# A change to a kernel

A Trainium2 kernel in raw Bass. Each change is traced through the code before it is run; then its result is given, and at the end why.

## The inputs

The reference program's inputs, by name, type and shape:

~~~text
x: float32 [16, 128, 256]
ctx_2048: float32 [16, 128, 256]
pos_BxS2: int32 [16, 128]
itok_BxS_4096_4607: int32 [16, 128]
L0_attn_wq: float32 [256, 256]
L0_attn_bq: float32 [256]
L0_attn_wk: float32 [256, 256]
L0_attn_bk: float32 [256]
L0_attn_wv: float32 [256, 256]
L0_attn_bv: float32 [256]
L0_attn_wo: float32 [256, 256]
L0_attn_bo: float32 [256]
L0_xattn_ssm_kernel: float32 [16, 256]
L0_xattn_D: float32 [16]
L0_ffn_gate_w: float32 [8, 256]
L0_ffn_w13: float32 [8, 512, 256]
L0_ffn_w2: float32 [8, 256, 256]
L0_ffn_sw1: float32 [256, 256]
L0_ffn_sw2: float32 [256, 256]
L0_ffn_sw3: float32 [256, 256]
L0_ffn_expert_bias: float32 [8]
L1_attn_Wq: float32 [256, 256]
L1_attn_Wk: float32 [256, 256]
L1_attn_Wv: float32 [256, 256]
L1_attn_Wo: float32 [256, 256]
L1_xattn_Wq: float32 [2048, 256]
L1_xattn_Wk: float32 [512, 256]
L1_xattn_Wv: float32 [512, 256]
L1_xattn_Wo: float32 [256, 2048]
L1_xattn_q_norm_w: float32 [128]
L1_xattn_k_norm_w: float32 [128]
L1_ffn_gate_w: float32 [16, 256]
L1_ffn_expert_gate_up: float32 [16, 352, 256]
L1_ffn_expert_down: float32 [16, 256, 176]
L1_ffn_shared_gate_up: float32 [1408, 256]
L1_ffn_shared_down: float32 [256, 704]
L1_ffn_shared_gate_vec: float32 [1, 256]
~~~

## The kernel

This version passes the check below. Parts that the changes do not touch are left out, as marked.

~~~python
from contextlib import ExitStack
import numpy as np
import concourse.bass as bass
from concourse import mybir
F32 = mybir.dt.float32
BF16 = mybir.dt.bfloat16
I32 = mybir.dt.int32
U32 = mybir.dt.uint32
ALU = mybir.AluOpType
ACT = mybir.ActivationFunctionType
AX = mybir.AxisListType
P = 128
NB = 16
D = 256
KC = D // P
NH = 16
LN_EPS = 1e-5
class Chain:
    def __init__(self, eng, sem, per, first=0):
        self.eng, self.sem, self.per, self.first = eng, sem, per, first
    def start(self, rnd):
        self.base, self.n = self.first + rnd * self.per, 0
    def link(self, ins):
        self.n += 1
        ins.then_inc(self.sem, 1)
        self.eng.wait_ge(self.sem, self.base + self.n)
    def end(self):
        assert self.n == self.per, (self.n, self.per)
# ... lines 29 to 36 left out
def each(eng, body, n=NB):
# ... lines 38 to 50 left out
def count(value):
    return max(value, 0) if isinstance(value, int) else value
def bcast(ap, n):
    return ap.unsqueeze(2).to_broadcast([ap.shape[0], ap.shape[1], n])
# ... lines 55 to 60 left out
    HD = D // NH
    X, ident = g["X"], g["ident"]
# ... lines 63 to 66 left out
        w = {k: sb(k, [P, KC, D]) for k in ("wq", "wk", "wv", "wo")}
# ... lines 68 to 71 left out
        xs = sb("xs", [P, D])
        xT = sb("xT", [P, KC, P])
        qT = sb("qT", [P, KC, P])
# ... lines 75 to 77 left out
        prob = sb("prob", [P, NH, P])
# ... lines 79 to 82 left out
        oT = sb("oT", [P, KC, P])
# ... lines 84 to 86 left out
        ps_s = ps("ps_s", [P, 4, 4, P])
# ... lines 88 to 91 left out
        ps_o = ps("ps_o", [P, 2, D])
        loaded, xs_in = sem("loaded"), sem("xs_in")
        xT_done, xT_in = sem("xT_done"), sem("xT_in")
        qk_done, v_done, q_in, k_in, v_in = sem("qk_done"), sem("v_done"), sem("q_in"), sem("k_in"), sem("v_in")
        s_done, s_read, s_ready, p_ready = sem("s_done"), sem("s_read"), sem("s_ready"), sem("p_ready")
        pT_done, pT_in, pv_done, o_ready = sem("pT_done"), sem("pT_in"), sem("pv_done"), sem("o_ready")
        oT_done, oT_in, y_done, y_read = sem("oT_done"), sem("oT_in"), sem("y_done"), sem("y_read")
        ve_ready, rstd_ready, xn_ready, x_out = sem("ve_ready"), sem("rstd_ready"), sem("xn_ready"), sem("x_out")
        nT_done, nT_in, ones_set = sem("nT_done"), sem("nT_in"), sem("ones_set")
        dfront, dback, fence = sem("dve_front"), sem("dve_back"), sem("fence")
# ... lines 102 to 114 left out
                def row(b):
                    sp.wait_ge(xT_done, b)
                    sp.dma_start(xs[:], X[:, b, :]).then_inc(xs_in, 16)
# ... lines 118 to 138 left out
                        m = nc.tensor.matmul(ps_xv[:, 1, :], xT[:, kc, :], w["wv"][:, kc, :],
                                             start=kc == 0, stop=kc == KC - 1)
# ... lines 141 to 287 left out
                def row(b):
                    pool.wait_ge(ve_ready, b + 1)
                    nc.gpsimd.tensor_tensor(rstd[:, 0:1], ve[:, 0:1], g["mhalf"][:, 0:1], ALU.pow).then_inc(rstd_ready, 1)
                each(pool, row)
def conv_stage(nc, g, ctxT_dram, kern_dram, d_dram):
    H, I = 16, 8
    N = I * I * NB
    X, ident, QT = g["X"], g["ident"], g["QT"]
# ... lines 296 to 312 left out
        kv_ready, y_done, y_read, out_ready = sem("kv_ready"), sem("y_done"), sem("y_read"), sem("out_ready")
        os_in, oT_done, res_in = sem("os_in"), sem("oT_done"), sem("res_in")
        ve_ready, rstd_ready, x_out, chain = sem("ve_ready"), sem("rstd_ready"), sem("x_out"), sem("dve_steps")
        fence = sem("fence")
# ... lines 317 to 343 left out
                def row(b):
                    pool.wait_ge(ve_ready, b + 1)
                    nc.gpsimd.tensor_tensor(rstd[:, 0:1], ve[:, 0:1], g["mhalf"][:, 0:1], ALU.pow).then_inc(rstd_ready, 1)
# ... lines 347 to 363 left out
                def row(b):
                    pe.wait_ge(os_in, b + 1)
                    pe.wait_ge(res_in, b)
                    for c in range(KC):
                        m = nc.tensor.transpose(yT.rearrange("p c i j b -> p (c i j b)")[:, c * P:(c + 1) * P], os_[:, c, :], ident[:])
                    m.then_inc(oT_done, 1)
# ... lines 370 to 373 left out
                def row(b):
                    act.wait_ge(oT_done, b)
                    nc.scalar.copy(os_[:], outT[:, :, :, b]).then_inc(os_in, 1)
# ... lines 377 to 399 left out
                def row(b):
                    cr.start(b)
                    dve.wait_ge(oT_done, b + 1)
                    nc.vector.tensor_tensor(res[:], yT.rearrange("p c i j b -> p (c i j b)")[:, 0:D], X[:, b, :],
                                            ALU.add).then_inc(res_in, 1)
                    dve.wait_ge(res_in, b + 1)
                    layer_norm_stats(nc, cr.link, res[:], stats, mv, ve, fence).then_inc(ve_ready, 1)
                    dve.wait_ge(rstd_ready, b + 1)
                    nc.vector.tensor_scalar(X[:, b, :], res[:], mv[:, 0:1], rstd[:, 0:1], ALU.subtract,
                                            ALU.mult).then_inc(x_out, 1)
                    dve.wait_ge(x_out, b + 1)
# ... lines 411 to 414 left out
    link(nc.vector.tensor_reduce(amax, v, AX.X, ALU.max, apply_absolute_value=True))
# ... lines 416 to 424 left out
def quantise_weights(nc, g, w13_dram, w2_dram, w13q, w2q):
    G, E, BL = 4, 8, 32
    NBL = G * D // BL
    with ExitStack() as ctx:
        sb = lambda n, s, dt=F32: ctx.enter_context(nc.sbuf_tensor(f"wq_{n}", s, dt))
        sem = stage_semaphores(nc, ctx, "wq")
# ... lines 431 to 434 left out
        scale, inv = ([sb(f"{n}{u}", [P, NBL]) for u in range(2)] for n in ("scale", "inv"))
        pt = [ctx.enter_context(nc.psum_tensor(f"wq_pt{u}", [P, 8, P], BF16)) for u in range(2)]
        v_in = [sem(f"v_in{u}") for u in range(2)]
        q_ready, t_done, t_in = sem("q_ready"), sem("t_done"), sem("t_in")
# ... lines 439 to 522 left out
def moe_mx_stage(nc, g, t, w13q, w2q):
    E, K, BL, F = 8, 2, 32, D
    X, ident, ident_b = g["X"], g["ident"], g["ident_b"]
    with ExitStack() as ctx:
        sb = lambda n, s, dt=F32: ctx.enter_context(nc.sbuf_tensor(f"mx_{n}", s, dt))
        sem = stage_semaphores(nc, ctx, "mx")
        ps = lambda n, s, dt=F32: ctx.enter_context(nc.psum_tensor(f"mx_{n}", s, dt))
        gw, sw13, sw2 = sb("gw", [P, KC, E]), sb("sw13", [P, KC, 2 * F]), sb("sw2", [P, F // P, D])
        ebias = sb("ebias", [P, E])
        xs, xT = sb("xs", [P, D]), sb("xT", [P, KC, P])
# ... lines 533 to 553 left out
        S = {n: sem(n) for n in (
            "loaded", "xs_in", "xT_done", "xT_in", "gate_done", "tanh_ready", "route_ready", "sh_done", "shs_ready", "sh_ready",
            "xq_ready", "dg_ready", "xe_done", "xe_in", "shT_done", "shT_in", "h_done", "silu_ready", "hv_ready", "hq_ready",
            "qT_done", "qT_in", "y_done", "y_read", "ve_ready", "rstd_ready", "x_out", "fence", "dve_front", "dve_back",
            "xinv_ready", "xscaled", "xrounded", "hinv_ready", "hscaled", "hrounded", "xv_ready")}
        blocks = lambda a: a.rearrange("p e (n k) -> p (e n) k", k=BL)
        with nc.Block() as block:
# ... lines 561 to 565 left out
                def row(b):
                    sp.wait_ge(S["xT_done"], b)
                    sp.wait_ge(S["xv_ready"], b)
                    sp.dma_start(xs[:], X[:, b, :]).then_inc(S["xs_in"], 16)
                each(sp, row)
            @block.tensor
            def _(pe):
                pe.wait_ge(S["loaded"], 64)
                def front(b):
# ... lines 575 to 587 left out
                def back(b):
# ... lines 589 to 629 left out
            def _(act):
                def front(b):
                    act.wait_ge(S["xT_done"], b + 1)
                    act.wait_ge(S["sh_done"], b)
                    nc.scalar.copy(xT[:], ps_t[:, 0, :].rearrange("p (c s) -> p c s", c=KC)).then_inc(S["xT_in"], 1)
                    act.wait_ge(S["gate_done"], b + 1)
                    act.wait_ge(S["route_ready"], b)
                    nc.scalar.activation(th[:], ps_t[:, 1, 0:E], ACT.Tanh, scale=0.5).then_inc(S["tanh_ready"], 1)
                    act.wait_ge(S["sh_done"], b + 1)
                    act.wait_ge(S["sh_ready"], b)
                    nc.scalar.activation(sl[:], ps_sh[:, 0:F], ACT.Silu).then_inc(S["shs_ready"], 1)
                def back(b):
# ... lines 642 to 658 left out
            def _(dve):
                dve.wait_ge(S["loaded"], 64)
                cf = Chain(dve, S["dve_front"], 17)
                cb = Chain(dve, S["dve_back"], 2 + 2 * 6)
                def front(b):
# ... lines 664 to 668 left out
                    nc.vector.sem_inc(S["fence"], 1)
                    cf.link(nc.vector.max(m8[:], ch8[:]))
                    nc.vector.sem_inc(S["fence"], 1)
# ... lines 672 to 696 left out
                def back(b):
# ... lines 698 to 710 left out
                    nc.vector.tensor_tensor(res[:], ps_qf[:, 1, :], X[:, b, :], ALU.add).then_inc(S["y_read"], 1)
                    dve.wait_ge(S["y_read"], b + 1)
                    layer_norm_stats(nc, cb.link, res[:], stats, mv, ve, S["fence"]).then_inc(S["ve_ready"], 1)
                    dve.wait_ge(S["rstd_ready"], b + 1)
                    nc.vector.tensor_scalar(X[:, b, :], res[:], mv[:, 0:1], rstd[:, 0:1], ALU.subtract,
                                            ALU.mult).then_inc(S["x_out"], 1)
                    dve.wait_ge(S["x_out"], b + 1)
# ... lines 718 to 720 left out
            def _(pool):
                def front(b):
                    pool.wait_ge(S["xv_ready"], b + 1)
                    pool.wait_ge(S["xe_done"], KC * b)
                    for k in range(K):
                        m = nc.gpsimd.tensor_tensor(dg[:, k], ident_b[:, :].unsqueeze(1).to_broadcast([P, E, P]),
                                                    bcast(oh[:, k, :], P), ALU.mult)
                    m.then_inc(S["dg_ready"], 1)
                    pool.wait_ge(S["xinv_ready"], b + 1)
                    nc.gpsimd.tensor_tensor(blocks(xv), blocks(xv), bcast(xinv[:, :], BL), ALU.mult).then_inc(S["xscaled"], 1)
                    pool.wait_ge(S["xrounded"], b + 1)
                    nc.gpsimd.tensor_tensor(blocks(xq), blocks(xv), bcast(xscale[:, :], BL), ALU.mult).then_inc(S["xq_ready"], 1)
                def back(b):
                    for half in range(2):
                        hvh, hqh = blocks(hv[:, 4 * half:4 * half + 4, :]), blocks(hq[:, 4 * half:4 * half + 4, :])
                        pool.wait_ge(S["hinv_ready"], 2 * b + half + 1)
                        nc.gpsimd.tensor_tensor(hvh, hvh, bcast(hinv[:, half], BL), ALU.mult).then_inc(S["hscaled"], 1)
                        pool.wait_ge(S["hrounded"], 2 * b + half + 1)
                        pool.wait_ge(S["qT_done"], count(2 * b + half - 1))
                        nc.gpsimd.tensor_tensor(hqh, hvh, bcast(hscale[:, half], BL), ALU.mult).then_inc(S["hq_ready"], 1)
                    pool.wait_ge(S["ve_ready"], b + 1)
                    nc.gpsimd.tensor_tensor(rstd[:, 0:1], ve[:, 0:1], g["mhalf"][:, 0:1], ALU.pow).then_inc(S["rstd_ready"], 1)
                rounds(pool, front, back)
def rounds2(eng, front, back):
    front(0, 0)
    front(1, 1)
    back(0, 0)
    with eng.Fori(1, NB // 2) as k:
        front(2 * k, 0)
        back(2 * k - 1, 1)
# ... lines 751 to 756 stand in the diff
def rope_tables(nc, g, pos_dram, cos_t, sin_t):
    HF = RHD // 2
    N = NB * 2
    with ExitStack() as ctx:
        sb = lambda n, s, dt=F32: ctx.enter_context(nc.sbuf_tensor(f"rt_{n}", s, dt))
        sem = stage_semaphores(nc, ctx, "rt")
        pos, posf, freq = sb("pos", [P, N], I32), sb("posf", [P, N]), sb("freq", [P, HF])
        ang, turns, arg = sb("ang", [P, N, HF]), sb("turns", [P, N, HF]), sb("arg", [P, N, HF])
        loaded, steps, arg_ready, sin_ready = sem("loaded"), sem("steps"), sem("arg_ready"), sem("sin_ready")
        with nc.Block() as block:
            @block.sync
            def _(sp):
                sp.dma_start(pos[:], pos_dram).then_inc(loaded, 16)
                sp.dma_start(freq[:], g["freq_dram"]).then_inc(loaded, 16)
            @block.vector
            def _(dve):
                dve.wait_ge(loaded, 32)
                ch = Chain(dve, steps, 2 + 2 * 6 + 1)
                ch.start(0)
                ch.link(nc.vector.tensor_copy(posf[:], pos[:]))
                ch.link(nc.vector.tensor_tensor(ang[:], bcast(posf[:, :], HF), freq[:, :].unsqueeze(1).to_broadcast([P, N, HF]), ALU.mult))
                for i, (quarter, shift) in enumerate(((0.0, 0.0), (0.25, np.pi / 2))):
                    ch.link(nc.vector.tensor_scalar(turns[:], ang[:], 1 / (2 * np.pi), quarter, ALU.mult, ALU.add))
                    ch.link(nc.vector.tensor_scalar(turns[:], turns[:], NEAREST, NEAREST, ALU.add, ALU.subtract))
                    dve.wait_ge(sin_ready, i)
                    ch.link(nc.vector.scalar_tensor_tensor(arg[:], turns[:], -TWO_PI[0], ang[:], ALU.mult, ALU.add))
                    ch.link(nc.vector.scalar_tensor_tensor(arg[:], turns[:], -TWO_PI[1], arg[:], ALU.mult, ALU.add))
# ... lines 784 to 794 left out
def cross_stage(nc, g, t, cos_t, sin_t):
    H, KH, HD, HF = 16, 4, RHD, RHD // 2
    REP, NG, NT, NP_ = H // KH, KH, 2, H // 2
    EPS, SCALE = 1e-6, float(np.float32(1.0) / np.sqrt(np.float32(HD)))
    X, ident = g["X"], g["ident"]
    with ExitStack() as ctx:
        sb = lambda n, s, dt=F32: ctx.enter_context(nc.sbuf_tensor(f"x_{n}", s, dt))
        ps = lambda n, s, dt=F32: ctx.enter_context(nc.psum_tensor(f"x_{n}", s, dt))
        two = lambda n, s: [sb(f"{n}{u}", s) for u in range(2)]
        wq, wk, wv, wo = sb("wq", [P, KC, H * HD]), sb("wk", [P, KC, KH * HD]), sb("wv", [P, KC, KH * HD]), sb("wo", [P, H, D])
        nw, ns = sb("nw", [P, 2, HD]), sb("ns", [P, 2, HD])
        xs, xT, cT = sb("xs", [P, D]), sb("xT", [P, KC, P]), sb("cT", [P, KC, P])
        tabs = sb("tabs", [P, 3, 2, HD])
        sqk, sqq = two("sqk", [P, KH, HD]), two("sqq", [P, REP, HD])
        own, other = two("own", [P, REP, HD]), two("other", [P, REP, HD])
        ssk, rk = two("ssk", [P, KH]), two("rk", [P, KH])
        kr = two("kr", [P, KH, HD])
        qr = sb("qr", [P, NG, REP, HD])
        ssq, rq = sb("ssq", [P, H]), sb("rq", [P, H])
        rs = two("rs", [P, H])
        qT, kT, v = two("qT", [P, NG, REP, P]), two("kT", [P, KH, NT, P]), two("v", [P, NT, KH * HD])
        mx, nb, sums, rsum = sb("mx", [P, H]), sb("nb", [P, H]), sb("sums", [P, H]), sb("rsum", [P, H])
        prob = two("prob", [P, 2, NT * P])
        pT = two("pT", [P, NT, REP, P])
        oT = sb("oT", [P, H, P])
        res = sb("res", [P, D])
        stats, mv, ve, rstd = sb("stats", [P, 6]), sb("mv", [P, 2]), sb("ve", [P, 1]), sb("rstd", [P, 1])
        F = [ps(f"F{i}", [P, REP, P]) for i in range(4)]
        ps_s = [ps(f"s{i}", [P, 2, NT * P]) for i in range(2)]
        ps_p = ps("p", [P, NT, 2, P])
        ps_o = ps("o", [P, REP, P])
        QBANK = (2, 3, 0, 1)
        sem = stage_semaphores(nc, ctx, "x")
        S = {n: sem(n) for n in (
# ... lines 829 to 835 stand in the diff
            def _(sp):
                for dst, k in ((wq, "wq"), (wk, "wk"), (wv, "wv"), (wo, "wo")):
                    sp.dma_start(dst[:], t["L1_xattn_" + k]).then_inc(S["loaded"], 16)
                sp.dma_start(nw.rearrange("p a d -> p (a d)"), t["L1_xattn_nw"].to_broadcast([P, 2 * HD])).then_inc(S["loaded"], 16)
                def row(b):
                    sp.wait_ge(S["xT_done"], b)
                    sp.dma_start(xs[:], X[:, b, :]).then_inc(S["xs_in"], 16)
                    sp.wait_ge(S["v_done"], 2 * b)
                    sp.dma_start(cT[:], t["ctxT_rows"][b] if isinstance(b, int) else
                                 t["ctxT_rows"][bass.ds(b, 1)].rearrange("a p c s -> p (a c) s")).then_inc(S["cT_in"], 16)
                each(sp, row)
            @block.tensor
            def _(pe):
                pe.wait_ge(S["loaded"], LOADED)
                def project(bank, x, w):
                    for kc in range(KC):
# ... lines 852 to 977 stand in the diff
                    for lo, hi in ((0, HF), (HF, 0)):
# ... lines 979 to 1025 stand in the diff
                    layer_norm_stats(nc, cb.link, res[:], stats, mv, ve, S["fence"]).then_inc(S["ve_ready"], 1)
                    dve.wait_ge(S["rstd_ready"], b + 1)
                    nc.vector.tensor_scalar(X[:, b, :], res[:], mv[:, 0:1], rstd[:, 0:1], ALU.subtract,
# ... lines 1029 to 1066 stand in the diff
def router(nc, g, gate_dram, cw):
    Q = 4
    X, ident = g["X"], g["ident"]
    with ExitStack() as ctx:
        sb = lambda n, s, dt=F32: ctx.enter_context(nc.sbuf_tensor(f"r_{n}", s, dt))
        sem = stage_semaphores(nc, ctx, "r")
        gw = sb("gw", [P, KC, RE + 1])
        xs, xT = sb("xs", [P, Q, D]), sb("xT", [P, Q, KC, P])
        lg, mx, th = sb("lg", [P, NB, RE]), sb("mx", [P, NB]), sb("th", [P, NB, 1])
        pr, sums = sb("pr", [P, NB, RE]), sb("sums", [P, NB])
        m8, idx, idxf = sb("m8", [P, NB, 8]), sb("idx", [P, NB, 8], U32), sb("idxf", [P, NB, 8])
        oh, chosen = sb("oh", [P, NB, RE]), sb("chosen", [P, NB, RE])
        psx = ctx.enter_context(nc.psum_tensor("r_psx", [P, Q, KC, P], F32))
        psl = ctx.enter_context(nc.psum_tensor("r_psl", [P, NB, RE + 1], F32))
        loaded, xs_in, xT_done, xT_in, l_done = sem("loaded"), sem("xs_in"), sem("xT_done"), sem("xT_in"), sem("l_done")
        lg_ready, exp_ready, steps = sem("lg_ready"), sem("exp_ready"), sem("steps")
        with nc.Block() as block:
            @block.sync
            def _(sp):
                sp.dma_start(gw[:], gate_dram).then_inc(loaded, 16)
                def quad(i):
                    sp.wait_ge(xT_done, i)
                    sp.dma_start(xs[:], X[:, bass.ds(Q * i, Q), :]).then_inc(xs_in, 16)
                each(sp, quad, NB // Q)
            @block.tensor
            def _(pe):
                pe.wait_ge(loaded, 16)
                def quad(i):
                    pe.wait_ge(xs_in, 16 * i + 16)
# ... lines 1096 to 1098 left out
                    m.then_inc(xT_done, 1)
                    pe.wait_ge(xT_in, i + 1)
# ... lines 1101 to 1146 left out
def moe_stage(nc, g, wgu_dram, wd_dram, cw):
    E = RE + SE
# ... lines 1149 to 1151 left out
    NG = NCH // 4
    X, ident = g["X"], g["ident"]
    with ExitStack() as ctx:
        sb = lambda n, s, dt=F32: ctx.enter_context(nc.sbuf_tensor(f"m_{n}", s, dt))
        ps = lambda n, s: ctx.enter_context(nc.psum_tensor(f"m_{n}", s, F32))
        sem = stage_semaphores(nc, ctx, "m")
        wgu, wd = sb("wgu", [P, KC, E, 2 * FI]), sb("wd", [P, NCH, D])
        xs = sb("xs", [P, D])
        xT = [sb(f"xT{u}", [P, KC, P]) for u in range(2)]
# ... lines 1161 to 1171 left out
        S = {n: sem(n) for n in ("xs_in", "xT_done", "xT_in", "h_done", "silu_ready", "h_ready", "hT_done", "hT_in", "y_done",
                                 "y_read", "ve_ready", "rstd_ready", "x_out", "fence", "dve_back")}
        last_of = [min(E - 1, (min(HID, (j + 1) * 4 * P) - 1) // FI) for j in range(NG)]
        with nc.Block() as block:
            @block.sync
            def _(sp):
# ... lines 1178 to 1181 left out
                def row(b):
                    sp.wait_ge(S["xT_done"], b)
                    sp.dma_start(xs[:], X[:, b, :]).then_inc(S["xs_in"], 16)
                each(sp, row)
            @block.tensor
            def _(pe):
                def front(b, u):
                    pe.wait_ge(S["xs_in"], 16 * b + 16)
                    pe.wait_ge(S["xT_in"], b)
                    for c in range(KC):
                        m = nc.tensor.transpose(ps_x[:, c, :], xs[:, c * P:(c + 1) * P], ident[:])
                    m.then_inc(S["xT_done"], 1)
# ... lines 1194 to 1213 left out
                def back(b, u):
# ... lines 1215 to 1235 left out
            def _(act):
                def front(b, u):
                    act.wait_ge(S["xT_done"], b + 1)
                    act.wait_ge(S["h_done"], count(E * (b - 1)))
                    nc.scalar.copy(xT[u][:], ps_x[:]).then_inc(S["xT_in"], 1)
# ... lines 1241 to 1265 left out
                def front(b, u):
                    pass
# ... lines 1268 to 1275 left out
                    nc.vector.tensor_tensor(res[:], ps_y[:], X[:, b, :], ALU.add).then_inc(S["y_read"], 1)
# ... lines 1277 to 1286 left out
                def row(b):
                    pool.wait_ge(S["ve_ready"], b + 1)
                    nc.gpsimd.tensor_tensor(rstd[:, 0:1], ve[:, 0:1], g["mhalf"][:, 0:1], ALU.pow).then_inc(S["rstd_ready"], 1)
                each(pool, row)
def build(nc, t, out):
    with ExitStack() as ctx:
# ... lines 1293 to 1311 left out
        with nc.sbuf_tensor("QT", [P, KC, P, NB], F32) as QT:
# ... lines 1313 to 1317 left out
        if STAGES >= 3:
            with nc.sbuf_tensor("w13q", [P, 8, KC, 2 * D], BF16) as w13q, nc.sbuf_tensor("w2q", [P, 8, KC, D], BF16) as w2q:
# ... lines 1320 to 1323 left out
        if STAGES >= 5:
            with nc.sbuf_tensor("cos_t", [P, NB, 2, RHD // 2], F32) as cos_t, nc.sbuf_tensor("sin_t", [P, NB, 2, RHD // 2], F32) as sin_t:
                rope_tables(nc, g, t["pos"], cos_t, sin_t)
                cross_stage(nc, g, t, cos_t, sin_t)
        if STAGES >= 6:
            with nc.sbuf_tensor("cw", [P, NB, RE + SE], F32) as cw:
# ... lines 1330 to 1391 left out
~~~

## The check

Each version is built for the chip and then run in the instruction-level simulator with its race detector on. The run must end, and the outputs must be finite and agree with the reference within bounds. A version can fail by a data race, a semaphore race, a deadlock, NaN or inf, wrong values, a read of memory that it has not written, or a refusal by the build. The simulator fills memory that was never written with NaN and refuses most reads of bytes that still belong to an earlier tile.

## Change 1, to the kernel above

~~~diff
--- before.py
+++ after.py
@@ -751,6 +751,25 @@
         front(2 * k + 1, 1)
         back(2 * k, 0)
     back(NB - 1, 1)
+def woven(eng, front, ahead, step, last, n=8):
+    def row(b, u, more=True):
+        for i in range(n):
+            if i + 1 < n:
+                ahead(b, u, i + 1)
+            if more:
+                front(b + 1, 1 - u, i)
+            step(b, u, i)
+        if more:
+            ahead(b + 1, 1 - u, 0)
+        last(b, u)
+    for i in range(n):
+        front(0, 0, i)
+    ahead(0, 0, 0)
+    row(0, 0)
+    with eng.Fori(0, NB // 2 - 1) as k:
+        row(2 * k + 1, 1)
+        row(2 * k + 2, 0)
+    row(NB - 1, 1, more=False)
 TWO_PI = (6.28125, 0.0019350051879882812, 3.0199159819304e-07)
 NEAREST = 1.5 * 2.0 ** 23
 RHD = 128
@@ -829,7 +848,7 @@
             "loaded", "xs_in", "cT_in", "xT_done", "xT_in", "k_done", "v_done", "v_in", "q_done", "ksq_ready", "qsq_ready",
             "k_parts", "k_mean", "q_parts", "k_ready", "kT_done", "kT_in", "q_ready", "qT_done", "qT_in", "q_mean", "rq_ready", "rs_ready",
             "tabs_ready", "s_done", "nb_ready", "exp_ready", "p_ready", "pT_done", "pT_in", "pv_done", "oT_in", "y_done", "y_read",
-            "ve_ready", "rstd_ready", "x_out", "fence", "dve_front", "dve_back", "pool_front", "ns_ready", "kadd")}
+            "ve_ready", "rstd_ready", "x_out", "fence", "max_ready", "dve_back", "pool_front", "ns_ready", "kadd")}
         LOADED = 16 * 5
         with nc.Block() as block:
             @block.sync
@@ -852,126 +871,152 @@
                         m = nc.tensor.matmul(F[bank].rearrange("p r d -> p (r d)"), x[:, kc, :], w[:, kc, :],
                                              start=kc == 0, stop=kc == KC - 1)
                     return m
-                def front(b, u):
-                    pe.wait_ge(S["xs_in"], 16 * b + 16)
-                    pe.wait_ge(S["qT_in"], NG * b)
-                    for c in range(KC):
-                        m = nc.tensor.transpose(F[0][:, c, :], xs[:, c * P:(c + 1) * P], ident[:])
-                    m.then_inc(S["xT_done"], 1)
-                    pe.wait_ge(S["xT_in"], b + 1)
-                    pe.wait_ge(S["cT_in"], 16 * b + 16)
-                    project(0, cT, wk).then_inc(S["k_done"], 1)
-                    project(1, xT, wk).then_inc(S["k_done"], 1)
-                    project(2, cT, wv).then_inc(S["v_done"], 1)
-                    project(3, xT, wv).then_inc(S["v_done"], 1)
-                    for j in range(NG):
-                        if j < 2:
+                def keys_transposed(b, i):
+                    pe.wait_ge(S["k_ready"], NT * b + i + 1)
+                    for h in range(KH):
+                        m = nc.tensor.transpose(F[i][:, h, :], kr[i][:, h, :], ident[:])
+                    m.then_inc(S["kT_done"], 1)
+                def queries(j):
+                    project(QBANK[j], xT, wq[:, :, j * REP * HD:(j + 1) * REP * HD]).then_inc(S["q_done"], 1)
+                def queries_transposed(b, j):
+                    pe.wait_ge(S["q_ready"], NG * b + j + 1)
+                    for h in range(REP):
+                        m = nc.tensor.transpose(F[QBANK[j]][:, h, :], qr[:, j, h, :], ident[:])
+                    m.then_inc(S["qT_done"], 1)
+                def front(b, u, i):
+                    if i == 0:
+                        pe.wait_ge(S["xs_in"], 16 * b + 16)
+                        pe.wait_ge(S["qT_in"], NG * b)
+                        for c in range(KC):
+                            m = nc.tensor.transpose(F[0][:, c, :], xs[:, c * P:(c + 1) * P], ident[:])
+                        m.then_inc(S["xT_done"], 1)
+                    if i == 1:
+                        pe.wait_ge(S["xT_in"], b + 1)
+                        pe.wait_ge(S["cT_in"], 16 * b + 16)
+                        project(0, cT, wk).then_inc(S["k_done"], 1)
+                        project(1, xT, wk).then_inc(S["k_done"], 1)
+                    if i == 2:
+                        project(2, cT, wv).then_inc(S["v_done"], 1)
+                        project(3, xT, wv).then_inc(S["v_done"], 1)
+                    if i == 3:
+                        for j in range(2):
                             pe.wait_ge(S["v_in"], NT * b + j + 1)
-                        else:
-                            i = j - 2
-                            pe.wait_ge(S["k_ready"], NT * b + i + 1)
-                            for h in range(KH):
-                                m = nc.tensor.transpose(F[i][:, h, :], kr[i][:, h, :], ident[:])
-                            m.then_inc(S["kT_done"], 1)
-                            pe.wait_ge(S["kT_in"], NT * b + i + 1)
-                        project(QBANK[j], xT, wq[:, :, j * REP * HD:(j + 1) * REP * HD]).then_inc(S["q_done"], 1)
-                    for j in range(NG):
-                        pe.wait_ge(S["q_ready"], NG * b + j + 1)
-                        for h in range(REP):
-                            m = nc.tensor.transpose(F[QBANK[j]][:, h, :], qr[:, j, h, :], ident[:])
-                        m.then_inc(S["qT_done"], 1)
-                def back(b, u):
-                    def scores(i):
-                        if i % 2 == 0:
-                            pe.wait_ge(S["qT_in"], NG * b + i // 2 + 1)
-                        pe.wait_ge(S["exp_ready"], count(NP_ * b + i - 1))
-                        for e in range(2):
-                            h = 2 * i + e
-                            m = nc.tensor.matmul(ps_s[i % 2][:, e, :], qT[u][:, h // REP, h % REP, :],
-                                                 kT[u][:, h // REP].rearrange("p t s -> p (t s)"), start=True, stop=True)
-                        m.then_inc(S["s_done"], 1)
-                    scores(0)
-                    for i in range(NP_):
-                        if i + 1 < NP_:
-                            scores(i + 1)
-                        pe.wait_ge(S["p_ready"], NP_ * b + i + 1)
-                        pe.wait_ge(S["pT_in"], NP_ * b + i)
-                        for e in range(2):
-                            for kt in range(NT):
-                                m = nc.tensor.transpose(ps_p[:, kt, e, :], prob[i % 2][:, e, kt * P:(kt + 1) * P], ident[:])
-                        m.then_inc(S["pT_done"], 1)
-                        if i % 2 == 1:
-                            j = i // 2
-                            pe.wait_ge(S["pT_in"], NP_ * b + i + 1)
-                            pe.wait_ge(S["oT_in"], NG * b + j)
-                            if j == 0:
-                                pe.wait_ge(S["y_read"], b)
-                            for kt in range(NT):
-                                m = nc.tensor.matmul(ps_o.rearrange("p r d -> p (r d)"), v[u][:, kt, j * HD:(j + 1) * HD],
-                                                     pT[j % 2][:, kt].rearrange("p r s -> p (r s)"), start=kt == 0, stop=kt == NT - 1)
-                            m.then_inc(S["pv_done"], 1)
+                            queries(j)
+                    if i == 4:
+                        for t_ in range(NT):
+                            keys_transposed(b, t_)
+                        pe.wait_ge(S["kT_in"], NT * b + 1)
+                        queries(2)
+                    if i == 5:
+                        pe.wait_ge(S["kT_in"], NT * b + 2)
+                        queries(3)
+                        queries_transposed(b, 0)
+                    if i == 6:
+                        queries_transposed(b, 1)
+                        queries_transposed(b, 2)
+                    if i == 7:
+                        queries_transposed(b, 3)
+                def scores(b, u, i):
+                    if i % 2 == 0:
+                        pe.wait_ge(S["qT_in"], NG * b + i // 2 + 1)
+                    pe.wait_ge(S["exp_ready"], count(NP_ * b + i - 1))
+                    for e in range(2):
+                        h = 2 * i + e
+                        m = nc.tensor.matmul(ps_s[i % 2][:, e, :], qT[u][:, h // REP, h % REP, :],
+                                             kT[u][:, h // REP].rearrange("p t s -> p (t s)"), start=True, stop=True)
+                    m.then_inc(S["s_done"], 1)
+                def values(b, u, i):
+                    pe.wait_ge(S["p_ready"], NP_ * b + i + 1)
+                    pe.wait_ge(S["pT_in"], NP_ * b + i)
+                    for e in range(2):
+                        for kt in range(NT):
+                            m = nc.tensor.transpose(ps_p[:, kt, e, :], prob[i % 2][:, e, kt * P:(kt + 1) * P], ident[:])
+                    m.then_inc(S["pT_done"], 1)
+                    if i % 2 == 1:
+                        j = i // 2
+                        pe.wait_ge(S["pT_in"], NP_ * b + i + 1)
+                        pe.wait_ge(S["oT_in"], NG * b + j)
+                        if j == 0:
+                            pe.wait_ge(S["y_read"], b)
+                        for kt in range(NT):
+                            m = nc.tensor.matmul(ps_o.rearrange("p r d -> p (r d)"), v[u][:, kt, j * HD:(j + 1) * HD],
+                                                 pT[j % 2][:, kt].rearrange("p r s -> p (r s)"), start=kt == 0, stop=kt == NT - 1)
+                        m.then_inc(S["pv_done"], 1)
+                def output(b, u):
                     pe.wait_ge(S["oT_in"], NG * b + NG)
                     y = ps_o.rearrange("p r d -> p (r d)")[:, 0:D]
                     for h in range(H):
                         m = nc.tensor.matmul(y, oT[:, h, :], wo[:, h, :], start=h == 0, stop=h == H - 1)
                     m.then_inc(S["y_done"], 1)
-                rounds2(pe, front, back)
+                woven(pe, front, scores, values, output)
             @block.scalar
             def _(act):
-                def front(b, u):
-                    act.wait_ge(S["xT_done"], b + 1)
-                    act.wait_ge(S["q_done"], NG * b)
-                    nc.scalar.copy(xT[:], F[0][:, 0:KC, :]).then_inc(S["xT_in"], 1)
-                    for i in range(NT):
-                        act.wait_ge(S["k_done"], NT * b + i + 1)
-                        act.wait_ge(S["k_parts"], count(NT * b + i - 1))
-                        nc.scalar.activation(sqk[i][:], F[i][:], ACT.Square).then_inc(S["ksq_ready"], 1)
-                    act.wait_ge(S["pv_done"], count(NG * b - NG))
-                    for i in range(NT):
-                        act.wait_ge(S["v_done"], NT * b + i + 1)
-                        nc.scalar.copy(v[u][:, i, :], F[2 + i].rearrange("p r d -> p (r d)")).then_inc(S["v_in"], 1)
-                    for j in range(NG):
-                        if j >= 2:
-                            i = j - 2
-                            act.wait_ge(S["kT_done"], NT * b + i + 1)
-                            nc.scalar.copy(kT[u][:, :, i, :], F[i][:]).then_inc(S["kT_in"], 1)
-                        act.wait_ge(S["q_done"], NG * b + j + 1)
-                        act.wait_ge(S["q_parts"], count(NG * b + j - 1))
-                        nc.scalar.activation(sqq[j % 2][:], F[QBANK[j]][:], ACT.Square).then_inc(S["qsq_ready"], 1)
-                    for j in range(NG):
-                        act.wait_ge(S["qT_done"], NG * b + j + 1)
-                        nc.scalar.copy(qT[u][:, j], F[QBANK[j]][:]).then_inc(S["qT_in"], 1)
-                def back(b, u):
-                    def exps(i):
-                        act.wait_ge(S["nb_ready"], NP_ * b + i + 1)
-                        act.wait_ge(S["pT_done"], count(NP_ * b + i - 1))
-                        for e in range(2):
-                            h = 2 * i + e
-                            m = nc.scalar.activation(prob[i % 2][:, e, :], ps_s[i % 2][:, e, :], ACT.Exp, bias=nb[:, h:h + 1],
-                                                     scale=rs[u][:, h:h + 1], accum_out=sums[:, h:h + 1])
-                        m.then_inc(S["exp_ready"], 1)
-                    exps(0)
-                    for i in range(NP_):
-                        if i + 1 < NP_:
-                            exps(i + 1)
-                        act.wait_ge(S["pT_done"], NP_ * b + i + 1)
-                        if i % 2 == 0:
-                            act.wait_ge(S["pv_done"], count(NG * b + i // 2 - 1))
-                        nc.scalar.copy(pT[i // 2 % 2][:, :, 2 * (i % 2):2 * (i % 2) + 2, :], ps_p[:]).then_inc(S["pT_in"], 1)
-                        if i % 2 == 1:
-                            j = i // 2
-                            act.wait_ge(S["pv_done"], NG * b + j + 1)
-                            if j == 0:
-                                act.wait_ge(S["y_done"], b)
-                            nc.scalar.copy(oT[:, REP * j:REP * (j + 1), :], ps_o[:]).then_inc(S["oT_in"], 1)
-                rounds2(act, front, back)
+                def square_queries(b, j):
+                    act.wait_ge(S["q_done"], NG * b + j + 1)
+                    act.wait_ge(S["q_parts"], count(NG * b + j - 1))
+                    nc.scalar.activation(sqq[j % 2][:], F[QBANK[j]][:], ACT.Square).then_inc(S["qsq_ready"], 1)
+                def take_queries(b, u, j):
+                    act.wait_ge(S["qT_done"], NG * b + j + 1)
+                    nc.scalar.copy(qT[u][:, j], F[QBANK[j]][:]).then_inc(S["qT_in"], 1)
+                def front(b, u, i):
+                    if i == 0:
+                        act.wait_ge(S["xT_done"], b + 1)
+                        act.wait_ge(S["q_done"], NG * b)
+                        nc.scalar.copy(xT[:], F[0][:, 0:KC, :]).then_inc(S["xT_in"], 1)
+                    if i == 1:
+                        for t_ in range(NT):
+                            act.wait_ge(S["k_done"], NT * b + t_ + 1)
+                            act.wait_ge(S["k_parts"], count(NT * b + t_ - 1))
+                            nc.scalar.activation(sqk[t_][:], F[t_][:], ACT.Square).then_inc(S["ksq_ready"], 1)
+                    if i == 2:
+                        act.wait_ge(S["pv_done"], count(NG * b - NG))
+                        for t_ in range(NT):
+                            act.wait_ge(S["v_done"], NT * b + t_ + 1)
+                            nc.scalar.copy(v[u][:, t_, :], F[2 + t_].rearrange("p r d -> p (r d)")).then_inc(S["v_in"], 1)
+                    if i == 3:
+                        square_queries(b, 0)
+                        square_queries(b, 1)
+                    if i == 4:
+                        for t_ in range(NT):
+                            act.wait_ge(S["kT_done"], NT * b + t_ + 1)
+                            nc.scalar.copy(kT[u][:, :, t_, :], F[t_][:]).then_inc(S["kT_in"], 1)
+                        square_queries(b, 2)
+                    if i == 5:
+                        square_queries(b, 3)
+                        take_queries(b, u, 0)
+                    if i == 6:
+                        take_queries(b, u, 1)
+                        take_queries(b, u, 2)
+                    if i == 7:
+                        take_queries(b, u, 3)
+                def exps(b, u, i):
+                    act.wait_ge(S["nb_ready"], NP_ * b + i + 1)
+                    act.wait_ge(S["pT_done"], count(NP_ * b + i - 1))
+                    for e in range(2):
+                        h = 2 * i + e
+                        m = nc.scalar.activation(prob[i % 2][:, e, :], ps_s[i % 2][:, e, :], ACT.Exp, bias=nb[:, h:h + 1],
+                                                 scale=rs[u][:, h:h + 1], accum_out=sums[:, h:h + 1])
+                    m.then_inc(S["exp_ready"], 1)
+                def values(b, u, i):
+                    act.wait_ge(S["pT_done"], NP_ * b + i + 1)
+                    if i % 2 == 0:
+                        act.wait_ge(S["pv_done"], count(NG * b + i // 2 - 1))
+                    nc.scalar.copy(pT[i // 2 % 2][:, :, 2 * (i % 2):2 * (i % 2) + 2, :], ps_p[:]).then_inc(S["pT_in"], 1)
+                    if i % 2 == 1:
+                        j = i // 2
+                        act.wait_ge(S["pv_done"], NG * b + j + 1)
+                        if j == 0:
+                            act.wait_ge(S["y_done"], b)
+                        nc.scalar.copy(oT[:, REP * j:REP * (j + 1), :], ps_o[:]).then_inc(S["oT_in"], 1)
+                def output(b, u):
+                    pass
+                woven(act, front, exps, values, output)
             @block.vector
             def _(dve):
                 dve.wait_ge(S["loaded"], LOADED)
                 nc.vector.tensor_scalar(ns[:, :, 0:HF], nw[:, :, HF:HD], -1.0, None, ALU.mult)
                 nc.vector.tensor_copy(ns[:, :, HF:HD], nw[:, :, 0:HF]).then_inc(S["ns_ready"], 1)
-                cf = Chain(dve, S["dve_front"], NT)
-                cb = Chain(dve, S["dve_back"], 2 + 2 * NP_)
+                cb = Chain(dve, S["dve_back"], 2 + NP_)
                 def parts(bank, which, own_, other_, ss, sq):
                     nc.vector.tensor_reduce(ss, sq, AX.X, ALU.add)
                     nc.vector.tensor_tensor(own_[:], bank[:], tabs[:, which, 0, :].unsqueeze(1).to_broadcast([P, REP, HD]), ALU.mult)
@@ -979,47 +1024,55 @@
                         m = nc.vector.tensor_tensor(other_[:, :, lo:lo + HF], bank[:, :, hi:hi + HF],
                                                     tabs[:, which, 1, lo:lo + HF].unsqueeze(1).to_broadcast([P, REP, HF]), ALU.mult)
                     return m
-                def front(b, u):
-                    cf.start(b)
-                    dve.wait_ge(S["tabs_ready"], b + 1)
-                    for i in range(NT):
-                        dve.wait_ge(S["ksq_ready"], NT * b + i + 1)
-                        dve.wait_ge(S["q_ready"], NG * b)
-                        dve.wait_ge(S["k_ready"], count(NT * b + i - 1))
-                        parts(F[i], 1 + i, own[i], other[i], ssk[i][:], sqk[i][:]).then_inc(S["k_parts"], 1)
-                        dve.wait_ge(S["k_parts"], NT * b + i + 1)
-                        nc.vector.tensor_scalar(ssk[i][:], ssk[i][:], 1.0 / HD, EPS, ALU.mult, ALU.add).then_inc(S["k_mean"], 1)
-                    for j in range(NG):
-                        dve.wait_ge(S["qsq_ready"], NG * b + j + 1)
-                        if j < 2:
-                            dve.wait_ge(S["k_ready"], NT * b + j + 1)
-                        else:
-                            dve.wait_ge(S["q_ready"], count(NG * b + j - 1))
-                        if j == 0:
-                            dve.wait_ge(S["rq_ready"], b)
-                        parts(F[QBANK[j]], 0, own[j % 2], other[j % 2], ssq[:, REP * j:REP * (j + 1)], sqq[j % 2][:]).then_inc(S["q_parts"], 1)
-                    dve.wait_ge(S["q_parts"], NG * b + NG)
-                    nc.vector.tensor_scalar(ssq[:], ssq[:], 1.0 / HD, EPS, ALU.mult, ALU.add).then_inc(S["q_mean"], 1)
-                    dve.wait_ge(S["rq_ready"], b + 1)
-                    nc.vector.tensor_scalar(rs[u][:], rq[:], SCALE, None, ALU.mult).then_inc(S["rs_ready"], 1)
-                    dve.wait_ge(S["rs_ready"], b + 1)
-                def back(b, u):
-                    cb.start(b)
-                    def row_max(i):
-                        hs = slice(2 * i, 2 * i + 2)
-                        dve.wait_ge(S["s_done"], NP_ * b + i + 1)
-                        cb.link(nc.vector.tensor_reduce(mx[:, hs], ps_s[i % 2][:], AX.X, ALU.max))
-                        nc.vector.scalar_tensor_tensor(nb[:, hs], mx[:, hs], -1.0, rs[u][:, hs], ALU.mult, ALU.mult).then_inc(S["nb_ready"], 1)
-                    row_max(0)
-                    for i in range(NP_):
-                        if i + 1 < NP_:
-                            row_max(i + 1)
-                        dve.wait_ge(S["exp_ready"], NP_ * b + i + 1)
-                        cb.link(nc.vector.reciprocal(rsum[:, 2 * i:2 * i + 2], sums[:, 2 * i:2 * i + 2]))
-                        for e in range(2):
-                            h = 2 * i + e
-                            m = nc.vector.tensor_scalar(prob[i % 2][:, e, :], prob[i % 2][:, e, :], rsum[:, h:h + 1], None, ALU.mult)
-                        m.then_inc(S["p_ready"], 1)
+                def query_parts(b, j):
+                    dve.wait_ge(S["qsq_ready"], NG * b + j + 1)
+                    if j < 2:
+                        dve.wait_ge(S["k_ready"], NT * b + j + 1)
+                    else:
+                        dve.wait_ge(S["q_ready"], count(NG * b + j - 1))
+                    if j == 0:
+                        dve.wait_ge(S["rq_ready"], b)
+                    parts(F[QBANK[j]], 0, own[j % 2], other[j % 2], ssq[:, REP * j:REP * (j + 1)], sqq[j % 2][:]).then_inc(S["q_parts"], 1)
+                def front(b, u, i):
+                    if i == 1:
+                        dve.wait_ge(S["tabs_ready"], b + 1)
+                        for t_ in range(NT):
+                            dve.wait_ge(S["ksq_ready"], NT * b + t_ + 1)
+                            dve.wait_ge(S["q_ready"], NG * b)
+                            dve.wait_ge(S["k_ready"], count(NT * b + t_ - 1))
+                            parts(F[t_], 1 + t_, own[t_], other[t_], ssk[t_][:], sqk[t_][:]).then_inc(S["k_parts"], 1)
+                            dve.wait_ge(S["k_parts"], NT * b + t_ + 1)
+                            nc.vector.tensor_scalar(ssk[t_][:], ssk[t_][:], 1.0 / HD, EPS, ALU.mult, ALU.add).then_inc(S["k_mean"], 1)
+                    if i == 3:
+                        query_parts(b, 0)
+                        query_parts(b, 1)
+                    if i == 4:
+                        query_parts(b, 2)
+                    if i == 5:
+                        query_parts(b, 3)
+                        dve.wait_ge(S["q_parts"], NG * b + NG)
+                        nc.vector.tensor_scalar(ssq[:], ssq[:], 1.0 / HD, EPS, ALU.mult, ALU.add).then_inc(S["q_mean"], 1)
+                    if i == 6:
+                        dve.wait_ge(S["rq_ready"], b + 1)
+                        nc.vector.tensor_scalar(rs[u][:], rq[:], SCALE, None, ALU.mult).then_inc(S["rs_ready"], 1)
+                def row_max(b, u, i):
+                    hs = slice(2 * i, 2 * i + 2)
+                    if i == 0:
+                        dve.wait_ge(S["rs_ready"], b + 1)
+                    dve.wait_ge(S["s_done"], NP_ * b + i + 1)
+                    nc.vector.tensor_reduce(mx[:, hs], ps_s[i % 2][:], AX.X, ALU.max).then_inc(S["max_ready"], 1)
+                    dve.wait_ge(S["max_ready"], NP_ * b + i + 1)
+                    nc.vector.scalar_tensor_tensor(nb[:, hs], mx[:, hs], -1.0, rs[u][:, hs], ALU.mult, ALU.mult).then_inc(S["nb_ready"], 1)
+                def normalise(b, u, i):
+                    if i == 0:
+                        cb.start(b)
+                    dve.wait_ge(S["exp_ready"], NP_ * b + i + 1)
+                    cb.link(nc.vector.reciprocal(rsum[:, 2 * i:2 * i + 2], sums[:, 2 * i:2 * i + 2]))
+                    for e in range(2):
+                        h = 2 * i + e
+                        m = nc.vector.tensor_scalar(prob[i % 2][:, e, :], prob[i % 2][:, e, :], rsum[:, h:h + 1], None, ALU.mult)
+                    m.then_inc(S["p_ready"], 1)
+                def output(b, u):
                     dve.wait_ge(S["y_done"], b + 1)
                     nc.vector.tensor_tensor(res[:], ps_o.rearrange("p r d -> p (r d)")[:, 0:D], X[:, b, :], ALU.add).then_inc(S["y_read"], 1)
                     dve.wait_ge(S["y_read"], b + 1)
@@ -1029,38 +1082,49 @@
                                             ALU.mult).then_inc(S["x_out"], 1)
                     dve.wait_ge(S["x_out"], b + 1)
                     cb.end()
-                rounds2(dve, front, back)
+                woven(dve, front, row_max, normalise, output)
             @block.gpsimd
             def _(pool):
                 cp = Chain(pool, S["pool_front"], NT)
-                def front(b, u):
-                    cp.start(b)
-                    if isinstance(b, int) and b == 0:
+                def add_queries(b, j):
+                    pool.wait_ge(S["q_parts"], NG * b + j + 1)
+                    pool.wait_ge(S["qT_done"], count(NG * (b - 1) + j + 1))
+                    nc.gpsimd.tensor_tensor(qr[:, j], own[j % 2][:], other[j % 2][:], ALU.add).then_inc(S["q_ready"], 1)
+                def front(b, u, i):
+                    if i == 0:
                         pool.wait_ge(S["ns_ready"], 1)
-                    pool.wait_ge(S["q_mean"], b)
-                    for which, (w, tok) in enumerate(((0, 1), (1, 0), (1, 1))):
-                        for k, (weights, table) in enumerate(((nw, cos_t), (ns, sin_t))):
-                            m = nc.gpsimd.tensor_tensor(tabs[:, which, k, :].rearrange("p (a f) -> p a f", a=2),
-                                                        weights[:, w, :].rearrange("p (a f) -> p a f", a=2),
-                                                        table[:, b, tok, :].unsqueeze(1).to_broadcast([P, 2, HF]), ALU.mult)
-                    m.then_inc(S["tabs_ready"], 1)
-                    for i in range(NT):
-                        pool.wait_ge(S["k_mean"], NT * b + i + 1)
-                        pool.wait_ge(S["kT_done"], count(NT * b + i - 1))
-                        nc.gpsimd.tensor_tensor(rk[i][:], ssk[i][:], g["mhalf"][:, 0:1].to_broadcast([P, KH]), ALU.pow)
-                        cp.link(nc.gpsimd.tensor_tensor(kr[i][:], own[i][:], other[i][:], ALU.add))
-                        nc.gpsimd.tensor_tensor(kr[i][:], kr[i][:], bcast(rk[i][:, :], HD), ALU.mult).then_inc(S["k_ready"], 1)
-                    for j in range(NG):
-                        pool.wait_ge(S["q_parts"], NG * b + j + 1)
-                        pool.wait_ge(S["qT_done"], count(NG * (b - 1) + j + 1))
-                        nc.gpsimd.tensor_tensor(qr[:, j], own[j % 2][:], other[j % 2][:], ALU.add).then_inc(S["q_ready"], 1)
-                    pool.wait_ge(S["q_mean"], b + 1)
-                    pool.wait_ge(S["rs_ready"], b)
-                    nc.gpsimd.tensor_tensor(rq[:], ssq[:], g["mhalf"][:, 0:1].to_broadcast([P, H]), ALU.pow).then_inc(S["rq_ready"], 1)
-                def back(b, u):
+                        pool.wait_ge(S["q_mean"], b)
+                        for which, (w, tok) in enumerate(((0, 1), (1, 0), (1, 1))):
+                            for k, (weights, table) in enumerate(((nw, cos_t), (ns, sin_t))):
+                                m = nc.gpsimd.tensor_tensor(tabs[:, which, k, :].rearrange("p (a f) -> p a f", a=2),
+                                                            weights[:, w, :].rearrange("p (a f) -> p a f", a=2),
+                                                            table[:, b, tok, :].unsqueeze(1).to_broadcast([P, 2, HF]), ALU.mult)
+                        m.then_inc(S["tabs_ready"], 1)
+                    if i == 1:
+                        cp.start(b)
+                        for t_ in range(NT):
+                            pool.wait_ge(S["k_mean"], NT * b + t_ + 1)
+                            pool.wait_ge(S["kT_done"], count(NT * b + t_ - 1))
+                            nc.gpsimd.tensor_tensor(rk[t_][:], ssk[t_][:], g["mhalf"][:, 0:1].to_broadcast([P, KH]), ALU.pow)
+                            cp.link(nc.gpsimd.tensor_tensor(kr[t_][:], own[t_][:], other[t_][:], ALU.add))
+                            nc.gpsimd.tensor_tensor(kr[t_][:], kr[t_][:], bcast(rk[t_][:, :], HD), ALU.mult).then_inc(S["k_ready"], 1)
+                        cp.end()
+                    if i == 3:
+                        add_queries(b, 0)
+                        add_queries(b, 1)
+                    if i == 4:
+                        add_queries(b, 2)
+                    if i == 5:
+                        add_queries(b, 3)
+                        pool.wait_ge(S["q_mean"], b + 1)
+                        pool.wait_ge(S["rs_ready"], b)
+                        nc.gpsimd.tensor_tensor(rq[:], ssq[:], g["mhalf"][:, 0:1].to_broadcast([P, H]), ALU.pow).then_inc(S["rq_ready"], 1)
+                def nothing(b, u, i):
+                    pass
+                def output(b, u):
                     pool.wait_ge(S["ve_ready"], b + 1)
                     nc.gpsimd.tensor_tensor(rstd[:, 0:1], ve[:, 0:1], g["mhalf"][:, 0:1], ALU.pow).then_inc(S["rstd_ready"], 1)
-                rounds2(pool, front, back)
+                woven(pool, front, nothing, nothing, output)
 RE, RK = 16, 4
 FI = 176
 SE = 704 // FI
~~~

### Trace

1. Hunks in order.
   - `woven` is added. It runs the pipeline in 8 slots per row: `ahead(i+1)`, `front(b+1, i)`, `step(i)`, then `ahead(b+1, 0)` and `last(b)`.
   - The semaphore list trades `dve_front` for `max_ready`.
   - PE: front is split into slots 0 to 7 over banks F[0..3]. Both key transposes now come ahead of `queries(2)`; before, only the first did. `scores`, `values` and `output` use ps_s, ps_p and ps_o.
   - ACT: the same split for xT, sqk, v, sqq, kT, qT, prob, pT, oT.
   - DVE: `cf` is removed, `cb` shrinks to 2 + NP_, row_max uses `max_ready`, and the `rs_ready` wait moves to `row_max` at i == 0.
   - Pool: same split, the `ns_ready` wait is unconditional, `cp.start` moves to slot 1 and `cp.end` is new.

2. Trip counts. `row(0,0)`, then k = 0..6 gives rows 1,2 up to 13,14, then `row(15,1,more=False)`. Fronts run for 0 (prologue) and for b+1 = 1..15. Parity: row 2k+1 has u=1 and its front is 2k+2 with 0; row 2k+2 has u=0 and its front is 2k+3 with 1. Row 14 calls `ahead(15,1,0)`. `n=8` equals NP_ = 16//2. Each item occurs once per row on every engine.

3. Chains. `cb` is started in `normalise` at i == 0, takes 8 reciprocal links, then those inside `layer_norm_stats`. Old total 2 + 16 had 8 maxima and 8 reciprocals, leaving 2; the new total 2 + 8 = 10 agrees. Between `cb.start(b)` and `cb.end()` runs `row_max(b+1,0)`, which no longer uses `cb`, so the base is not disturbed. `cp` has one link per key tile, 2 = NT, so the new `cp.end()` holds. `cf` had no links before.

4. Could scores overwrite ps_s too early? `scores(b,i)` waits `exp_ready` 8b+i-1, so exps 0..i-2 have completed, and i-2 was the last user of that bank. At the row seam `scores(b+1,0)` waits 8b+7, meaning exps(b,6) read ps_s[0]. The DVE maximum of that tile precedes, through `nb_ready`. DVE and ACT reads of one ps_s bank are also apart, since exps waits `nb_ready`, which follows the completed reduce via `max_ready`. No bank conflict here.

5. prob, sums, nb at the seam. `exps(b+1,0)` waits `pT_done` 8b+7: transposes 0..6 of row b are done, prob[0] was tile 6, and `p_ready` for those came after the reciprocals read sums. `row_max(b+1,i)` writes nb after `s_done`, which follows `exp_ready` 8(b+1)+i-1, beyond exps(b,i). mx is rewritten only after that same chain.

6. rs, with its end-of-front wait gone. Writer: slot 6, `rs[u]` then `rs_ready`. First reader: `row_max(b,u,0)`, preceded by `dve.wait_ge(S["rs_ready"], b + 1)`. Later row_max calls are after it on DVE, and ACT reads rs after `nb_ready`. Overwrite of rs[1-u] in row b slot 6 meets readers of row b-1; DVE has already waited `exp_ready` 8b+6 in `normalise(b,5)`, which is past exps(b-1,7). Ordered.

7. kT, qT, v now written while row b attends. `front(b+1)` writes index 1-u; row b reads u. Readers of 1-u are from row b-1. For kT and qT, ACT waited `nb_ready` 8b through exps(b-1,7), which follows `s_done`. For v, ACT waits `pv_done` NG*(b+1)-NG = 4b, all value products of b-1. At b+1 = 1 this is 0 after `count(...)` was allowed for front 0; v[1] is fresh. PE reads kT after `kT_in` 2b+2 in slot 5 and v after `v_in` 2b+2 in slot 3.

8. F banks. Slot 0 waits `qT_in` 4b, so all four banks were emptied by ACT. Slot 1 reuses F[0] after `xT_in`. Slot 3 overwrites F[2] and F[3] after `v_in` 2b+1 and 2b+2. Slot 4 overwrites F[0] and F[1] with key transposes after `k_ready`, which follows `k_mean`, `k_parts` and `ksq_ready`, hence both readers. `queries(2)` to F[0] waits `kT_in` 2b+1; `queries(3)` to F[1] waits 2b+2. `queries_transposed(0)` to F[2] waits `q_ready` 4b+1, after both the square and the parts. ACT and DVE on one bank are kept apart by `ksq_ready` and `qsq_ready`.

9. Does moving the key transposes deadlock? `keys_transposed(b,1)` waits `k_ready` 2b+2. Pool's second key waits `k_mean` 2b+2 and `kT_done` 2b, the previous row. DVE slot 1 waits `ksq_ready` 2b+2; ACT waits `k_parts` 2b+1. All this lies in slot 1. In slot 4 PE issues both transposes before waiting `kT_in`, and ACT's copies need just `kT_done`. Closed.

10. Remaining slot waits.
    - ahead: `scores(i+1)` needs exps up to i-1, `exps(i+1)` needs `pT_done` 8b+i, both from earlier slots.
    - Front 3: DVE needs `k_ready`, from Pool slot 1. Front 4: DVE j=2 waits `q_ready` 4b+1, Pool slot 3. Front 5: j=3 waits 4b+2; Pool waits `q_mean` b+1, and DVE issues that after `q_parts` 4b+4, needing no Pool result of slot 5. Front 6: DVE waits `rq_ready`, Pool slot 5. PE slot 7 waits `q_ready` 4b+4, Pool slot 5.
    - step: ACT copies pT before waiting `pv_done`, and PE waits that `pT_in` first.
    No wait points to a later slot.

11. Row end. PE: scores(b+1,0), then output(b) after `oT_in` 4b+4. ACT exps(b+1,0) follows its last oT copy, so output is not held by it. DVE row_max(b+1,0) needs only scores(b+1,0), `qT_in` from slot 5 and `rs_ready`. DVE output(b) needs `y_done` and Pool's `rstd_ready`; Pool has then only finished fronts. `values(b+1,1)` on PE waits `y_read` b+1, supplied before DVE enters row b+1. `oT` is overwritten after `y_done` b.

12. Temporary buffers. own/other: key parts wait `q_ready` NG*b, query j<2 waits `k_ready` 2b+j+1, j≥2 waits `q_ready` 4b+j-1. sqq is guarded by `q_parts` 4b+j-1, ssq by `rq_ready` b, rq by `rs_ready` b, tabs by `q_mean` b, qr[:, j] by `qT_done` 4(b-1)+j+1, kr by `kT_done` 2b+t-1. xT is overwritten after `q_done` 4b, xs after `xT_done` b, cT after `v_done` 2b. pT at even i waits `pv_done` 4b+i/2-1, past group j-2.

13. Removed first-round condition: `pool.wait_ge(S["ns_ready"], 1)` now repeats; the count stays at 1, so it always passes. `max_ready` has one incrementer, DVE, and each wait follows its own increment. No operand, shape or allocation changed, and Pool still touches no PSUM, in keeping with the Trainium skill's PSUM page.

14. Weighing. No fault was found. The riskiest new access is ACT writing `v[1-u]` and `kT[1-u]` during row b's attention; `act.wait_ge(S["pv_done"], count(NG * b - NG))` and the preceding `nb_ready` waits close it. The moved `rs` read is closed by the `rs_ready` wait in `row_max`. The forecast is that the version passes, with residual doubt over loop expressions in the builder.

Verdict before the run: it passes the check (chance of passing: 91 in 100).

### Result

The version passed the check.

## Why change 1 passed

A near version failed with a data race:

~~~text
RaceCondition: Single-core race (core 0)
READ(x_mx) without proper synchronization with prior op WRITE(x_mx) which is DVE instruction #1994, but this READ is only synchronized with DVE instructions through #1993.
Prior Instruction I-4782 : DVE TensorReduce wait:S[x_s_done]>=R[DVE_tmp_4779] out=[dt.float32@x_mx_set+2:[[16, 128], [1, 2]]] in=[dt.float32@x_s1_set:[[512, 128], [256, 2], [1, 256]]] op=AluOpType.max axis=AxisListType.X  update:S[x_dve_max]++1
[cut]
~~~

From that version to this one:

~~~diff
--- before.py
+++ after.py
@@ -849,5 +849,5 @@
             "k_parts", "k_mean", "q_parts", "k_ready", "kT_done", "kT_in", "q_ready", "qT_done", "qT_in", "q_mean", "rq_ready", "rs_ready",
             "tabs_ready", "s_done", "nb_ready", "exp_ready", "p_ready", "pT_done", "pT_in", "pv_done", "oT_in", "y_done", "y_read",
-            "ve_ready", "rstd_ready", "x_out", "fence", "dve_max", "dve_back", "pool_front", "ns_ready", "kadd")}
+            "ve_ready", "rstd_ready", "x_out", "fence", "max_ready", "dve_back", "pool_front", "ns_ready", "kadd")}
         LOADED = 16 * 5
         with nc.Block() as block:
@@ -1017,5 +1017,4 @@
                 nc.vector.tensor_scalar(ns[:, :, 0:HF], nw[:, :, HF:HD], -1.0, None, ALU.mult)
                 nc.vector.tensor_copy(ns[:, :, HF:HD], nw[:, :, 0:HF]).then_inc(S["ns_ready"], 1)
-                cm = Chain(dve, S["dve_max"], NP_)
                 cb = Chain(dve, S["dve_back"], 2 + NP_)
                 def parts(bank, which, own_, other_, ss, sq):
@@ -1060,8 +1059,8 @@
                     hs = slice(2 * i, 2 * i + 2)
                     if i == 0:
-                        cm.start(b)
                         dve.wait_ge(S["rs_ready"], b + 1)
                     dve.wait_ge(S["s_done"], NP_ * b + i + 1)
-                    cm.link(nc.vector.tensor_reduce(mx[:, hs], ps_s[i % 2][:], AX.X, ALU.max))
+                    nc.vector.tensor_reduce(mx[:, hs], ps_s[i % 2][:], AX.X, ALU.max).then_inc(S["max_ready"], 1)
+                    dve.wait_ge(S["max_ready"], NP_ * b + i + 1)
                     nc.vector.scalar_tensor_tensor(nb[:, hs], mx[:, hs], -1.0, rs[u][:, hs], ALU.mult, ALU.mult).then_inc(S["nb_ready"], 1)
                 def normalise(b, u, i):
~~~

The easiest place to break is the DVE wait between the `mx` maximum and the `nb` instruction that reads it. Its index runs across the loop edge: `woven` calls `ahead(b + 1, 1 - u, 0)` at the end of one row and `ahead(b, u, i + 1)` in the next.

`Chain.start` stores `self.base` in Python while the code is built. In the near version, `row(0, 0)` ended with `cm.start(1)`, so the base was the constant 8. The body of `eng.Fori` is written once, so its first `cm.link`, at `i` = 1, waited for 8 + 2 = 10 on every trip. That is right for row 1. Row 3 needs 26, and the semaphore is already past 10.

The message fits: the unsynchronised write goes to `x_mx_set+2` from `x_s1_set`, which is `i` = 1. The reader is cut; likely it is the following `scalar_tensor_tensor`.

Here `dve.wait_ge(S["max_ready"], NP_ * b + i + 1)` takes the count from the current `b`. `cb` is safe because `cb.start(b)` in `normalise` and all its links and `cb.end()` lie in one row.

The rule that DVE program order alone does not protect this read comes from the message, and the Trainium skill's VectorE page agrees: its DRAIN does not make a same-engine read-after-write safe. The near version on a chip: not run.

The trace in hindsight. The forecast was right. Step 3 came nearest: it saw that `row_max(b+1,0)` runs between `cb.start(b)` and `cb.end()` and does not use `cb`. Step 13 noted that each `max_ready` wait follows its own increment. Neither asked what a stored base does across `Fori`, and step 14 ranked `v` and `kT` as the riskiest instead.

Step 9 is false in "ACT waits `k_parts` 2b+1": `count(NT * b + t_ - 1)` gives 2b at `t_` = 1. The absence of a deadlock still follows.

Step 10 is false in "ACT copies pT before waiting `pv_done`" for even `i`: there the wait for 4b + i/2 - 1 comes before the copy. That group finished in an earlier slot.

The pass settles, in the simulator, the doubt over loop expressions. Step 3's two links in `layer_norm_stats` rest on left-out lines.

To carry over. When a pipeline rewrite starts a counter helper in one row and continues it in the next, check whether its base, stored while the code is built, is still right on later trips of a loop whose body is written once; a wait computed from the current index avoids this.
